# A change to a kernel

A Trainium2 kernel in Tile for eight cores. Each change is traced through the code before it is run; then its result is given, and at the end why.

## The inputs

From the reference program:

~~~python
kernel_name = 'mk_prb_d1_jaxref_r4_a5c8c1'
~~~

The reference program's inputs, by name, type and shape, before any split over the cores:

~~~text
L0_attn_x: bfloat16 [8, 1024, 256]
L0_attn_Wq: bfloat16 [256, 1024]
L0_attn_bq: bfloat16 [1024]
L0_attn_Wkv: bfloat16 [256, 256]
L0_attn_bkv: bfloat16 [256]
L0_attn_Wo: bfloat16 [1024, 256]
L0_ffn_W_r: bfloat16 [256, 256]
L0_ffn_W_k: bfloat16 [256, 256]
L0_ffn_W_v: bfloat16 [256, 256]
L0_ffn_mu_r: bfloat16 [256]
L0_ffn_mu_k: bfloat16 [256]
~~~

## The kernel

This version passes the check below.

~~~python
import math
import numpy as np
import concourse.bass as bass
import concourse.tile as tile
from concourse import mybir
from concourse.kernels.custom_comms.operand import get_peer_info
from concourse.kernels.custom_comms.mesh import tile_mesh_allgather_device
from concourse.libnrt import ArmIdentity
BF16 = mybir.dt.bfloat16
I32 = mybir.dt.int32
F32 = mybir.dt.float32
ACTF = mybir.ActivationFunctionType
ALU = mybir.AluOpType
PE, ACT, DVE, POOL, SP = (
    mybir.EngineType.PE,
    mybir.EngineType.Activation,
    mybir.EngineType.DVE,
    mybir.EngineType.Pool,
    mybir.EngineType.SP,
)
T, E, H, D = 1024, 256, 8, 128
NT = T // 128
SCALE = 1.0 / math.sqrt(D)
EPS = 1e-5
HGROUPS = [(0, 3), (3, 3), (6, 2)]
REC_LO, REC_HI = 1e-25, 1e25
SENDS = [(0, 2), (2, 2), (4, 2), (6, 1), (7, 1)]
def input_shard_spec():
    return {"L0_attn_x": (("core_a", "core_b", "hbm"), None, None)}
def _pe_table():
    pos = np.arange(T, dtype=np.float32)[:, None]
    inv = np.exp(-math.log(10000.0) * np.arange(0, D, 2, dtype=np.float32) / D).astype(np.float32)
    ang = pos * inv[None, :]
    pe = np.zeros((T, D), np.float32)
    pe[:, 0::2] = np.sin(ang)
    pe[:, 1::2] = np.cos(ang)
    return np.ascontiguousarray(pe.T)
def _core_table():
    arms = [ArmIdentity(k, n=512) for k in range(512)]
    return {(a.pa.node_id, a.logical % 128): a.pa for a in arms}
def kernel(tc: tile.TileContext, ins: dict, outs: list) -> None:
    import ml_dtypes
    nc = tc.nc
    out = outs[0]
    x = ins["L0_attn_x"][0]
    cores = _core_table()
    pe_np = _pe_table().astype(ml_dtypes.bfloat16)
    pe_dram = nc.inline_tensor(pe_np, name="pe_table")
    from contextlib import ExitStack
    with ExitStack() as es:
        cst = es.enter_context(tc.sbuf_pool(name="cst", bufs=1))
        wrk = es.enter_context(tc.sbuf_pool(name="wrk", bufs=2))
        pts = es.enter_context(tc.sbuf_pool(name="pts", bufs=6))
        ps_s = es.enter_context(tc.psum_pool(name="ps_s", bufs=2))
        ps_o = es.enter_context(tc.psum_pool(name="ps_o", bufs=2))
        ps_m = es.enter_context(tc.psum_pool(name="ps_m", bufs=2))
        x_sb = cst.tile([128, NT, E], BF16, name="x_sb")
        xr_ = x.rearrange("(t p) e -> p t e", p=128)
        nc.sync.dma_start(out=x_sb[:, 0:4, :], in_=xr_[:, 0:4, :])
        wkv = cst.tile([128, 2, 256], BF16, name="wkv")
        nc.scalar.dma_start(out=wkv[:], in_=ins["L0_attn_Wkv"].rearrange("(c p) n -> p c n", p=128))
        wq = cst.tile([128, 2, H * D], BF16, name="wq")
        nc.scalar.dma_start(out=wq[:], in_=ins["L0_attn_Wq"].rearrange("(c p) n -> p c n", p=128))
        pe = cst.tile([128, T], BF16, name="pe")
        nc.sync.dma_start(out=pe[:], in_=pe_dram[:, :])
        nc.sync.dma_start(out=x_sb[:, 4:8, :], in_=xr_[:, 4:8, :])
        bq = cst.tile([128, H], BF16, name="bq")
        nc.gpsimd.dma_start(out=bq[:], in_=ins["L0_attn_bq"].rearrange("(h d) -> d h", d=D))
        bkv = cst.tile([128, 2], BF16, name="bkv")
        nc.gpsimd.dma_start(out=bkv[:], in_=ins["L0_attn_bkv"].rearrange("(c d) -> d c", d=D))
        bv = cst.tile([128, D], BF16, name="bv")
        nc.gpsimd.dma_start(out=bv[:], in_=ins["L0_attn_bkv"][D : 2 * D].partition_broadcast(128))
        mu = cst.tile([128, 2, 2], BF16, name="mu")
        nc.gpsimd.dma_start(out=mu[:, 0, :], in_=ins["L0_ffn_mu_r"].rearrange("(c d) -> d c", d=128))
        nc.gpsimd.dma_start(out=mu[:, 1, :], in_=ins["L0_ffn_mu_k"].rearrange("(c d) -> d c", d=128))
        wffn = cst.tile([128, 3, 2, 256], BF16, name="wffn")
        for i, nme in enumerate(("L0_ffn_W_r", "L0_ffn_W_k", "L0_ffn_W_v")):
            nc.sync.dma_start(out=wffn[:, i], in_=ins[nme].rearrange("(c p) n -> p c n", p=128))
        wo = cst.tile([128, H, E], BF16, name="wo")
        nc.sync.dma_start(out=wo[:], in_=ins["L0_attn_Wo"].rearrange("(h d) e -> d h e", d=D))
        ident = cst.tile([128, 128], BF16, name="ident")
        nc.gpsimd.memset(ident[:], 1.0)
        nc.gpsimd.affine_select(
            out=ident[:], in_=ident[:], pattern=[[-1, 128]], compare_op=ALU.is_equal,
            fill=0.0, base=0, channel_multiplier=1,
        )
        xT = cst.tile([128, 2, T + 2], BF16, name="xT")
        nc.vector.memset(xT[:, :, 0:1], 0.0)
        vaug = cst.tile([128, NT, D + 1], BF16, name="vaug")
        nc.vector.memset(vaug[:, :, D : D + 1], 1.0)
        recv = []
        for i, (q0, n) in enumerate(SENDS):
            r = cst.tile([128, 8, n * E], BF16, name=f"recv{i}")
            nc.gpsimd.memset(r[:].bitcast(F32), 0.0)
            recv.append(r)
        recs = cst.tile([128, NT * H], F32, name="recs")
        ones = cst.tile([128, 128], BF16, name="ones")
        nc.vector.memset(ones[:], 1.0)
        flag = cst.tile([128, 1], I32, name="flag")
        flags = cst.tile([128, 8, 1], I32, name="flags")
        mine = [cst.tile([128, n * E], BF16, name=f"mine{i}") for i, (q0, n) in enumerate(SENDS)]
        mv = cst.tile([128, NT, 2], F32, name="mv")
        rstd = cst.tile([128, NT], F32, name="rstd")
        kT = cst.tile([128, T], BF16, name="kT")
        qT = cst.tile([128, H, T], BF16, name="qT")
        y = cst.tile([128, NT, E], F32, name="y")
        wT = cst.tile([128, 3, 2, 256], BF16, name="wT")
        def ln_half(hf):
            t0 = hf * 4
            for t in range(t0, t0 + 4):
                st = wrk.tile([128, 6], F32, name="st", bufs=4)
                nc.vector.bn_stats(out=st[:], in_=x_sb[:, t, :])
                nc.vector.bn_aggr(out=mv[:, t, :], in_=st[:])
            lv = wrk.tile([128, 4], F32, name="lv")
            nc.vector.tensor_scalar(lv[:], mv[:, t0 : t0 + 4, 1], EPS, None, ALU.add)
            nc.scalar.activation(lv[:], lv[:], ACTF.Ln)
            nc.scalar.activation(rstd[:, t0 : t0 + 4], lv[:], ACTF.Exp, scale=-0.5)
            pt = ps_m.tile([128, 2, 512], BF16, name="m")
            for t in range(t0, t0 + 4):
                xn = wrk.tile([128, E], BF16, name="xn", bufs=4)
                nc.vector.tensor_scalar(
                    xn[:], x_sb[:, t, :], mv[:, t, 0:1], rstd[:, t : t + 1], ALU.subtract, ALU.mult
                )
                for c in range(2):
                    nc.tensor.transpose(
                        pt[:, c, (t - t0) * 128 : (t - t0 + 1) * 128], xn[:, c * 128 : (c + 1) * 128], ident[:]
                    )
            nc.scalar.copy(out=xT[:, :, 1 + hf * 512 : 1 + (hf + 1) * 512], in_=pt[:])
        def kv_half(hf):
            cs = slice(hf * 512, (hf + 1) * 512)
            pk = ps_m.tile([128, 512], F32, name="m")
            for c in range(2):
                nc.tensor.matmul(
                    pk[:], wkv[:, c, 0:D], xT[:, c, 1 + hf * 512 : 1 + (hf + 1) * 512], start=c == 0, stop=c == 1
                )
            nc.vector.scalar_tensor_tensor(kT[:, cs], pk[:], bkv[:, 0:1], pe[:, cs], ALU.add, ALU.add)
            pv = ps_m.tile([128, 4, D], F32, name="m")
            for i in range(4):
                t = hf * 4 + i
                for c in range(2):
                    nc.tensor.matmul(
                        pv[:, i, :], xT[:, c, 1 + t * 128 : 1 + (t + 1) * 128], wkv[:, c, D : 2 * D],
                        start=c == 0, stop=c == 1,
                    )
            nc.vector.tensor_tensor(
                vaug[:, hf * 4 : hf * 4 + 4, 0:D], pv[:], bv[:].unsqueeze(1).to_broadcast([128, 4, D]), ALU.add
            )
        def q_half(hf, h):
            cs = slice(hf * 512, (hf + 1) * 512)
            pq = ps_m.tile([128, 512], F32, name="m")
            for c in range(2):
                nc.tensor.matmul(
                    pq[:], wq[:, c, h * D : (h + 1) * D], xT[:, c, 1 + hf * 512 : 1 + (hf + 1) * 512],
                    start=c == 0, stop=c == 1,
                )
            nc.vector.scalar_tensor_tensor(qT[:, h, cs], pq[:], bq[:, h : h + 1], pe[:, cs], ALU.add, ALU.add)
        def w_transpose(i):
            pt = ps_m.tile([128, 2, 256], BF16, name="m")
            for do in range(2):
                for c in range(2):
                    nc.tensor.transpose(
                        pt[:, c, do * 128 : (do + 1) * 128], wffn[:, i, do, c * 128 : (c + 1) * 128], ident[:]
                    )
            if i == 2:
                nc.scalar.mul(out=wT[:, i], in_=pt[:], mul=0.5)
            else:
                nc.scalar.copy(out=wT[:, i], in_=pt[:])
        mixes = {}
        def mix(hf):
            a = hf * 512
            d = wrk.tile([128, 2, 512], BF16, name="dx")
            nc.gpsimd.tensor_tensor(d[:], xT[:, :, 1 + a : 513 + a], xT[:, :, a : 512 + a], ALU.subtract)
            res = []
            for i in range(2):
                m = wrk.tile([128, 2, 512], BF16, name=f"mix{i}")
                for c in range(2):
                    nc.vector.scalar_tensor_tensor(
                        m[:, c, :], d[:, c, :], mu[:, i, c : c + 1], xT[:, c, a : 512 + a], ALU.mult, ALU.add
                    )
                res.append(m)
            mixes[hf] = res
        def ffn_half(hf):
            xr, xk = mixes[hf]
            ka = wrk.tile([128, 2, 512], BF16, name="ka")
            for dc in range(2):
                pk = ps_m.tile([128, 512], F32, name="m")
                for c in range(2):
                    nc.tensor.matmul(
                        pk[:], wT[:, 1, c, dc * 128 : (dc + 1) * 128], xk[:, c, :], start=c == 0, stop=c == 1
                    )
                rk = wrk.tile([128, 512], BF16, name="rk")
                nc.scalar.activation(rk[:], pk[:], ACTF.Relu)
                nc.gpsimd.tensor_tensor(ka[:, dc, :], rk[:], rk[:], ALU.mult)
            for tp in range(2):
                pr = ps_m.tile([128, 2, E], F32, name="m")
                for i in range(2):
                    tt = tp * 2 + i
                    for c in range(2):
                        nc.tensor.matmul(
                            pr[:, i, :], xr[:, c, tt * 128 : (tt + 1) * 128], wT[:, 0, c, :], start=c == 0, stop=c == 1
                        )
                th = wrk.tile([128, 2, E], BF16, name="th")
                nc.scalar.activation(th[:], pr[:], ACTF.Tanh, scale=0.5)
                pv = ps_m.tile([128, 2, E], F32, name="m")
                for i in range(2):
                    tt = tp * 2 + i
                    for c in range(2):
                        nc.tensor.matmul(
                            pv[:, i, :], ka[:, c, tt * 128 : (tt + 1) * 128], wT[:, 2, c, :], start=c == 0, stop=c == 1
                        )
                tg = hf * 4 + tp * 2
                nc.vector.scalar_tensor_tensor(y[:, tg : tg + 2, :], th[:], 1.0, pv[:], ALU.add, ALU.mult)
                nc.gpsimd.tensor_tensor(y[:, tg : tg + 2, :], y[:, tg : tg + 2, :], x_sb[:, tg : tg + 2, :], ALU.add)
        zero_reg = nc.gpsimd.to_reg(0.0)
        ots = {}
        def attn(qt):
            OT = wrk.tile([128, H, 128], BF16, name="OT", bufs=3)
            nj = qt + 1
            for h0, nh in HGROUPS:
                o = ps_o.tile([128, 3, D + 1], F32, name="o")
                first = True
                for j0 in range(0, nj, 2):
                    jn = min(2, nj - j0)
                    s = ps_s.tile([128, 2, 512], F32, name="s")
                    for jj in range(jn):
                        j = j0 + jj
                        nc.tensor.matmul(
                            s[:, jj, 0 : nh * 128], kT[:, j * 128 : (j + 1) * 128],
                            qT[:, h0 : h0 + nh, qt * 128 : (qt + 1) * 128], start=True, stop=True,
                        )
                    p = pts.tile([128, 2, 3 * 128], BF16, name="p")
                    nc.scalar.activation(p[:, 0:jn, 0 : nh * 128], s[:, 0:jn, 0 : nh * 128], ACTF.Exp, scale=SCALE)
                    if j0 + jn == nj:
                        dg = p[:, jn - 1, 0 : nh * 128]
                        nc.gpsimd.affine_select(
                            out=dg, in_=dg, pattern=[[0, nh], [1, 128]], compare_op=ALU.is_ge,
                            fill=zero_reg, base=0, channel_multiplier=-1,
                        )
                    for jj in range(jn):
                        j = j0 + jj
                        for hh in range(nh):
                            nc.tensor.matmul(
                                o[:, hh, :], p[:, jj, hh * 128 : (hh + 1) * 128], vaug[:, j, :],
                                start=first, stop=j == nj - 1, skip_group_check=True,
                            )
                            first = False
                rec = recs[:, qt * H + h0 : qt * H + h0 + nh]
                nc.vector.reciprocal(rec, o[:, 0:nh, D])
                on = wrk.tile([128, 3, D], BF16, name="on", bufs=3)
                nc.vector.tensor_tensor(
                    on[:, 0:nh, :], o[:, 0:nh, 0:D], rec.unsqueeze(2).to_broadcast([128, nh, D]), ALU.mult
                )
                pt = ps_m.tile([128, 3, 128], BF16, name="m")
                for hh in range(nh):
                    nc.tensor.transpose(pt[:, hh, :], on[:, hh, :], ident[:])
                nc.vector.tensor_copy(OT[:, h0 : h0 + nh, :], pt[:, 0:nh, :])
            ots[qt] = OT
        def fin(qt):
            OT = ots[qt]
            po = ps_m.tile([128, E], F32, name="m")
            for h in range(H):
                nc.tensor.matmul(po[:], OT[:, h, :], wo[:, h, :], start=h == 0, stop=h == H - 1)
            for i, (q0, n) in enumerate(SENDS):
                if q0 <= qt < q0 + n:
                    k = qt - q0
                    nc.vector.tensor_tensor(mine[i][:, k * E : (k + 1) * E], po[:], y[:, qt, :], ALU.add)
        def check_rows():
            cl = wrk.tile([128, NT * H], F32, name="cl", bufs=1)
            nc.vector.tensor_scalar(cl[:], recs[:], REC_LO, REC_HI, ALU.max, ALU.min)
            ne = wrk.tile([128, NT * H], BF16, name="ne", bufs=1)
            nc.vector.tensor_tensor(ne[:], recs[:], cl[:], ALU.not_equal)
            pc = ps_m.tile([128, NT * H], F32, name="m")
            nc.tensor.matmul(pc[:], ones[:], ne[:], start=True, stop=True)
            with nc.allow_low_precision("row counts are small integers"):
                nc.vector.tensor_reduce(out=flag[:], in_=pc[:], axis=mybir.AxisListType.X, op=ALU.max)
            cc.remote_dma_broadcast_einops(
                flags[:], flag[:], remote_sem=cc.sems[len(SENDS)], repeat="R p f -> S p R f"
            )
        def safe_path():
            mask = cst.tile([128, 1920], F32, name="sf_mask")
            nc.gpsimd.memset(mask[:], 0.0)
            nc.gpsimd.affine_select(
                out=mask[:], in_=mask[:], pattern=[[-1, 1920]], compare_op=ALU.is_ge,
                fill=-1e30, base=896, channel_multiplier=1,
            )
            mine_all = cst.tile([128, NT * E], BF16, name="sf_mine")
            every = cst.tile([128, 8, NT * E], BF16, name="sf_every")
            with tc.For_i(0, NT, 1) as qi:
                with tc.For_i(0, H, 1) as hi:
                    sc = cst.tile([128, T], F32, name="sf_sc")
                    for c in range(2):
                        ps = ps_m.tile([128, 512], F32, name="m")
                        nc.tensor.matmul(
                            ps[:], qT[:, bass.ds(hi, 1), bass.ds(qi * 128, 128)].rearrange("p a b -> p (a b)"),
                            kT[:, c * 512 : (c + 1) * 512], start=True, stop=True,
                        )
                        nc.vector.tensor_tensor(
                            sc[:, c * 512 : (c + 1) * 512], ps[:],
                            mask[:, bass.ds(896 + c * 512 - qi * 128, 512)], ALU.add,
                        )
                    mx = cst.tile([128, 1], F32, name="sf_mx")
                    nc.vector.tensor_reduce(out=mx[:], in_=sc[:], axis=mybir.AxisListType.X, op=ALU.max)
                    nc.vector.tensor_scalar(mx[:], mx[:], -SCALE, None, ALU.mult)
                    pr = cst.tile([128, T], BF16, name="sf_p")
                    den = cst.tile([128, 1], F32, name="sf_den")
                    nc.scalar.activation(pr[:], sc[:], ACTF.Exp, bias=mx[:], scale=SCALE, accum_out=den[:])
                    nc.vector.reciprocal(den[:], den[:])
                    tp = ps_m.tile([128, NT, 128], BF16, name="m")
                    for j in range(NT):
                        nc.tensor.transpose(tp[:, j, :], pr[:, j * 128 : (j + 1) * 128], ident[:])
                    pT = cst.tile([128, NT, 128], BF16, name="sf_pT")
                    nc.vector.tensor_copy(pT[:], tp[:])
                    o = ps_m.tile([128, D], F32, name="m")
                    for j in range(NT):
                        nc.tensor.matmul(o[:], pT[:, j, :], vaug[:, j, 0:D], start=j == 0, stop=j == NT - 1)
                    on = cst.tile([128, D], BF16, name="sf_on")
                    nc.vector.tensor_scalar(on[:], o[:], den[:], None, ALU.mult)
                    to = ps_m.tile([128, 128], BF16, name="m")
                    nc.tensor.transpose(to[:], on[:], ident[:])
                    oT = cst.tile([128, 128], BF16, name="sf_oT")
                    nc.vector.tensor_copy(oT[:], to[:])
                    po = ps_m.tile([128, E], F32, name="m")
                    nc.tensor.matmul(
                        po[:], oT[:], wo[:, bass.ds(hi, 1), :].rearrange("p a b -> p (a b)"), start=True, stop=True
                    )
                    yq = y[:, bass.ds(qi, 1), :].rearrange("p a b -> p (a b)")
                    nc.vector.tensor_tensor(yq, yq, po[:], ALU.add)
            nc.vector.tensor_copy(mine_all[:], y[:].rearrange("p a b -> p (a b)"))
            tile_mesh_allgather_device(
                tc, every[:], mine_all[:], "R p f -> S p R f", replica_groups=[list(range(8))]
            )
            for t in range(NT):
                nc.sync.dma_start(
                    out=out.rearrange("b (t p) e -> p b t e", p=128)[:, :, t, :],
                    in_=every[:, :, t * E : (t + 1) * E],
                )
        with tc.collective(
            replica_groups=[list(range(8))], shared_outs=[r[:] for r in recv] + [flags[:]], sems=len(SENDS) + 1
        ) as cc:
            def send(i):
                q0, n = SENDS[i]
                for arm in tc.SwitchCoreId([POOL]):
                    rank = arm.logical % 8
                    base = arm.logical % 128 - rank
                    me = cores[(arm.pa.node_id, arm.logical % 128)]
                    if rank == 0:
                        total = 0
                        for r in range(1, 8):
                            src = cores[(arm.pa.node_id, base + r)]
                            total += bin(get_peer_info(src, me).peer_dma_mask).count("1")
                        if i == 0:
                            cc.wait_entry_barrier(synchronizes=[])
                        cc.wait_inc(cc.sems[i], total, acquire=[recv[i][:]])
                    else:
                        tgt = cores[(arm.pa.node_id, base)]
                        info = get_peer_info(me, tgt)
                        cc.remote_dma(
                            recv[i][:, rank, :], mine[i][:], remote_sem=cc.sems[i],
                            pid=info.peer_pid, routing_id=info.peer_routing_id,
                            dma_engine_mask=info.peer_dma_mask,
                        )
                ov = out.rearrange("b (t p) e -> p b t e", p=128)
                nc.sync.dma_start(
                    out=ov[:, 0, q0 : q0 + n, :], in_=mine[i][:].rearrange("p (t e) -> p t e", t=n)
                )
                for t in range(n):
                    nc.sync.dma_start(
                        out=ov[:, 1:8, q0 + t, :], in_=recv[i][:, 1:8, t * E : (t + 1) * E]
                    )
            ln_half(0)
            kv_half(0)
            for h in range(H):
                q_half(0, h)
            ln_half(1)
            attn(0)
            kv_half(1)
            for i in range(3):
                w_transpose(i)
            mix(0)
            attn(1)
            ffn_half(0)
            fin(0)
            fin(1)
            send(0)
            attn(2)
            for h in range(4):
                q_half(1, h)
            fin(2)
            attn(3)
            for h in range(4, 8):
                q_half(1, h)
            fin(3)
            send(1)
            mix(1)
            attn(4)
            ffn_half(1)
            fin(4)
            attn(5)
            fin(5)
            send(2)
            attn(6)
            fin(6)
            send(3)
            attn(7)
            check_rows()
            fin(7)
            send(4)
            cc.wait_inc(cc.sems[len(SENDS)], 16, acquire=[flags[:]])
        any_bad = cst.tile([128, 1], I32, name="any_bad")
        with nc.allow_low_precision("integer maximum of row counts"):
            nc.vector.tensor_reduce(out=any_bad[:], in_=flags[:, :, 0], axis=mybir.AxisListType.X, op=ALU.max)
        bad = nc.values_load(any_bad[0:1, 0:1])
        with tc.If(bad > 0, preferred_fallthrough_block=False):
            safe_path()
~~~

## The check

Each version is built for the chip and then run in the instruction-level simulator with its race detector on. The run must end, and the outputs must be finite and agree with the reference within bounds. A version can fail by a data race, a semaphore race, a deadlock, NaN or inf, wrong values, a read of memory that it has not written, or a refusal by the build. The simulator fills memory that was never written with NaN and refuses most reads of bytes that still belong to an earlier tile. Tile gives a tile its slot at its first write; tiles of one tag take their slots in the order in which the code first writes them, while other ready work may be reordered; a deadlock over slots is found when the kernel is built. The race detector takes semaphore waits and drains, with what follows from them, as order. Queue order serves between TensorE's matmuls and transposes, except in the row-tile case below; on another engine it does not order a compute instruction's write after an earlier compute instruction's read, whatever the distance. It also counts as data races, when nothing orders them, two engines on one PSUM bank and 32-partition quadrant, reads included; two matmuls from different row tiles of one tiling mode into one bank and quadrant; and two Pool instructions in which different Q7 cores both read or both write the same 16 partitions, the cores being counted from each operand's start partition. A wait on an engine's compute instruction covers its earlier compute instructions. Most reads of SBUF or PSUM bytes last written under another tensor's name are refused, padding included.

## Change 1, to the kernel above

~~~diff
--- before.py
+++ after.py
@@ -24,7 +24,8 @@
 EPS = 1e-5
 HGROUPS = [(0, 3), (3, 3), (6, 2)]
 REC_LO, REC_HI = 1e-25, 1e25
-SENDS = [(0, 2), (2, 2), (4, 2), (6, 1), (7, 1)]
+ORDER = [1, 2, 3, 4, 5, 6, 7, 0]
+SENDS = [(1, 2), (3, 2), (5, 2), (7, 1), (0, 1)]
 def input_shard_spec():
     return {"L0_attn_x": (("core_a", "core_b", "hbm"), None, None)}
 def _pe_table():
@@ -50,40 +51,43 @@
     with ExitStack() as es:
         cst = es.enter_context(tc.sbuf_pool(name="cst", bufs=1))
         wrk = es.enter_context(tc.sbuf_pool(name="wrk", bufs=2))
-        pts = es.enter_context(tc.sbuf_pool(name="pts", bufs=6))
+        pts = es.enter_context(tc.sbuf_pool(name="pts", bufs=8))
         ps_s = es.enter_context(tc.psum_pool(name="ps_s", bufs=2))
         ps_o = es.enter_context(tc.psum_pool(name="ps_o", bufs=2))
         ps_m = es.enter_context(tc.psum_pool(name="ps_m", bufs=2))
         x_sb = cst.tile([128, NT, E], BF16, name="x_sb")
         xr_ = x.rearrange("(t p) e -> p t e", p=128)
-        nc.sync.dma_start(out=x_sb[:, 0:4, :], in_=xr_[:, 0:4, :])
         wkv = cst.tile([128, 2, 256], BF16, name="wkv")
-        nc.scalar.dma_start(out=wkv[:], in_=ins["L0_attn_Wkv"].rearrange("(c p) n -> p c n", p=128))
         wq = cst.tile([128, 2, H * D], BF16, name="wq")
-        nc.scalar.dma_start(out=wq[:], in_=ins["L0_attn_Wq"].rearrange("(c p) n -> p c n", p=128))
         pe = cst.tile([128, T], BF16, name="pe")
+        rows = cst.tile([16, 128], BF16, name="rows")
+        bv = cst.tile([128, D], BF16, name="bv")
+        wffn = cst.tile([128, 3, 2, 256], BF16, name="wffn")
+        wo = cst.tile([128, H, E], BF16, name="wo")
+        nc.sync.dma_start(out=x_sb[:, 0:2, :], in_=xr_[:, 0:2, :])
+        nc.scalar.dma_start(out=x_sb[:, 2:4, :], in_=xr_[:, 2:4, :])
+        nc.sync.dma_start(out=wkv[:], in_=ins["L0_attn_Wkv"].rearrange("(c p) n -> p c n", p=128))
+        nc.scalar.dma_start(out=rows[0:8, :], in_=ins["L0_attn_bq"].rearrange("(h d) -> h d", d=D))
         nc.sync.dma_start(out=pe[:], in_=pe_dram[:, :])
+        nc.scalar.dma_start(out=rows[8:10, :], in_=ins["L0_attn_bkv"].rearrange("(c d) -> c d", d=D))
+        nc.sync.dma_start(out=wq[:], in_=ins["L0_attn_Wq"].rearrange("(c p) n -> p c n", p=128))
+        nc.scalar.dma_start(out=rows[10:12, :], in_=ins["L0_ffn_mu_r"].rearrange("(c d) -> c d", d=128))
         nc.sync.dma_start(out=x_sb[:, 4:8, :], in_=xr_[:, 4:8, :])
-        bq = cst.tile([128, H], BF16, name="bq")
-        nc.gpsimd.dma_start(out=bq[:], in_=ins["L0_attn_bq"].rearrange("(h d) -> d h", d=D))
-        bkv = cst.tile([128, 2], BF16, name="bkv")
-        nc.gpsimd.dma_start(out=bkv[:], in_=ins["L0_attn_bkv"].rearrange("(c d) -> d c", d=D))
-        bv = cst.tile([128, D], BF16, name="bv")
-        nc.gpsimd.dma_start(out=bv[:], in_=ins["L0_attn_bkv"][D : 2 * D].partition_broadcast(128))
-        mu = cst.tile([128, 2, 2], BF16, name="mu")
-        nc.gpsimd.dma_start(out=mu[:, 0, :], in_=ins["L0_ffn_mu_r"].rearrange("(c d) -> d c", d=128))
-        nc.gpsimd.dma_start(out=mu[:, 1, :], in_=ins["L0_ffn_mu_k"].rearrange("(c d) -> d c", d=128))
-        wffn = cst.tile([128, 3, 2, 256], BF16, name="wffn")
+        nc.scalar.dma_start(out=rows[12:14, :], in_=ins["L0_ffn_mu_k"].rearrange("(c d) -> c d", d=128))
         for i, nme in enumerate(("L0_ffn_W_r", "L0_ffn_W_k", "L0_ffn_W_v")):
             nc.sync.dma_start(out=wffn[:, i], in_=ins[nme].rearrange("(c p) n -> p c n", p=128))
-        wo = cst.tile([128, H, E], BF16, name="wo")
         nc.sync.dma_start(out=wo[:], in_=ins["L0_attn_Wo"].rearrange("(h d) e -> d h e", d=D))
+        ones = cst.tile([128, 128], BF16, name="ones")
+        nc.vector.memset(ones[:], 1.0)
+        warm = cst.tile([128, 512], BF16, name="warm")
+        nc.vector.memset(warm[:], 0.0)
+        nc.vector.memset(rows[:], 0.0)
         ident = cst.tile([128, 128], BF16, name="ident")
-        nc.gpsimd.memset(ident[:], 1.0)
         nc.gpsimd.affine_select(
-            out=ident[:], in_=ident[:], pattern=[[-1, 128]], compare_op=ALU.is_equal,
+            out=ident[:], in_=ones[:], pattern=[[-1, 128]], compare_op=ALU.is_equal,
             fill=0.0, base=0, channel_multiplier=1,
         )
+        nc.gpsimd.dma_start(out=bv[:], in_=ins["L0_attn_bkv"][D : 2 * D].partition_broadcast(128))
         xT = cst.tile([128, 2, T + 2], BF16, name="xT")
         nc.vector.memset(xT[:, :, 0:1], 0.0)
         vaug = cst.tile([128, NT, D + 1], BF16, name="vaug")
@@ -91,11 +95,9 @@
         recv = []
         for i, (q0, n) in enumerate(SENDS):
             r = cst.tile([128, 8, n * E], BF16, name=f"recv{i}")
-            nc.gpsimd.memset(r[:].bitcast(F32), 0.0)
+            (nc.vector if i < 2 else nc.gpsimd).memset(r[:].bitcast(F32), 0.0)
             recv.append(r)
         recs = cst.tile([128, NT * H], F32, name="recs")
-        ones = cst.tile([128, 128], BF16, name="ones")
-        nc.vector.memset(ones[:], 1.0)
         flag = cst.tile([128, 1], I32, name="flag")
         flags = cst.tile([128, 8, 1], I32, name="flags")
         mine = [cst.tile([128, n * E], BF16, name=f"mine{i}") for i, (q0, n) in enumerate(SENDS)]
@@ -105,35 +107,46 @@
         qT = cst.tile([128, H, T], BF16, name="qT")
         y = cst.tile([128, NT, E], F32, name="y")
         wT = cst.tile([128, 3, 2, 256], BF16, name="wT")
-        def ln_half(hf):
-            t0 = hf * 4
-            for t in range(t0, t0 + 4):
+        cols = cst.tile([128, 16], F32, name="cols")
+        def warm_up(n):
+            pw = ps_m.tile([128, 512], F32, name="m")
+            for _ in range(n):
+                nc.tensor.matmul(pw[:], warm[:, 0:128], warm[:], start=True, stop=True)
+        def ln_stats(t0):
+            for t in (t0, t0 + 1):
                 st = wrk.tile([128, 6], F32, name="st", bufs=4)
                 nc.vector.bn_stats(out=st[:], in_=x_sb[:, t, :])
                 nc.vector.bn_aggr(out=mv[:, t, :], in_=st[:])
-            lv = wrk.tile([128, 4], F32, name="lv")
-            nc.vector.tensor_scalar(lv[:], mv[:, t0 : t0 + 4, 1], EPS, None, ALU.add)
-            nc.scalar.activation(lv[:], lv[:], ACTF.Ln)
-            nc.scalar.activation(rstd[:, t0 : t0 + 4], lv[:], ACTF.Exp, scale=-0.5)
-            pt = ps_m.tile([128, 2, 512], BF16, name="m")
-            for t in range(t0, t0 + 4):
-                xn = wrk.tile([128, E], BF16, name="xn", bufs=4)
+            nc.gpsimd.tensor_scalar(rstd[:, t0 : t0 + 2], mv[:, t0 : t0 + 2, 1], EPS, -0.5, ALU.add, ALU.pow)
+            res = []
+            for t in (t0, t0 + 1):
+                xn = wrk.tile([128, E], BF16, name="xn", bufs=8)
                 nc.vector.tensor_scalar(
                     xn[:], x_sb[:, t, :], mv[:, t, 0:1], rstd[:, t : t + 1], ALU.subtract, ALU.mult
                 )
+                res.append(xn)
+            return res
+        def ln_transpose(t0, xns):
+            pt = ps_m.tile([128, 2, 256], BF16, name="m")
+            for i, xn in enumerate(xns):
                 for c in range(2):
                     nc.tensor.transpose(
-                        pt[:, c, (t - t0) * 128 : (t - t0 + 1) * 128], xn[:, c * 128 : (c + 1) * 128], ident[:]
-                    )
-            nc.scalar.copy(out=xT[:, :, 1 + hf * 512 : 1 + (hf + 1) * 512], in_=pt[:])
-        def kv_half(hf):
+                        pt[:, c, i * 128 : (i + 1) * 128], xn[:, c * 128 : (c + 1) * 128], ident[:]
+                    )
+            nc.scalar.copy(out=xT[:, :, 1 + t0 * 128 : 1 + (t0 + 2) * 128], in_=pt[:])
+        def bias_cols():
+            pt = ps_m.tile([128, 16], BF16, name="m")
+            nc.tensor.transpose(pt[:], rows[:], ident[0:16, 0:16])
+            nc.scalar.copy(out=cols[:], in_=pt[:])
+        def k_half(hf):
             cs = slice(hf * 512, (hf + 1) * 512)
             pk = ps_m.tile([128, 512], F32, name="m")
             for c in range(2):
                 nc.tensor.matmul(
                     pk[:], wkv[:, c, 0:D], xT[:, c, 1 + hf * 512 : 1 + (hf + 1) * 512], start=c == 0, stop=c == 1
                 )
-            nc.vector.scalar_tensor_tensor(kT[:, cs], pk[:], bkv[:, 0:1], pe[:, cs], ALU.add, ALU.add)
+            nc.vector.scalar_tensor_tensor(kT[:, cs], pk[:], cols[:, 8:9], pe[:, cs], ALU.add, ALU.add)
+        def v_half(hf):
             pv = ps_m.tile([128, 4, D], F32, name="m")
             for i in range(4):
                 t = hf * 4 + i
@@ -153,7 +166,7 @@
                     pq[:], wq[:, c, h * D : (h + 1) * D], xT[:, c, 1 + hf * 512 : 1 + (hf + 1) * 512],
                     start=c == 0, stop=c == 1,
                 )
-            nc.vector.scalar_tensor_tensor(qT[:, h, cs], pq[:], bq[:, h : h + 1], pe[:, cs], ALU.add, ALU.add)
+            nc.vector.scalar_tensor_tensor(qT[:, h, cs], pq[:], cols[:, h : h + 1], pe[:, cs], ALU.add, ALU.add)
         def w_transpose(i):
             pt = ps_m.tile([128, 2, 256], BF16, name="m")
             for do in range(2):
@@ -165,7 +178,7 @@
                 nc.scalar.mul(out=wT[:, i], in_=pt[:], mul=0.5)
             else:
                 nc.scalar.copy(out=wT[:, i], in_=pt[:])
-        mixes = {}
+        mixes, kacts, tanhs = {}, {}, {}
         def mix(hf):
             a = hf * 512
             d = wrk.tile([128, 2, 512], BF16, name="dx")
@@ -175,95 +188,47 @@
                 m = wrk.tile([128, 2, 512], BF16, name=f"mix{i}")
                 for c in range(2):
                     nc.vector.scalar_tensor_tensor(
-                        m[:, c, :], d[:, c, :], mu[:, i, c : c + 1], xT[:, c, a : 512 + a], ALU.mult, ALU.add
+                        m[:, c, :], d[:, c, :], cols[:, 10 + 2 * i + c : 11 + 2 * i + c],
+                        xT[:, c, a : 512 + a], ALU.mult, ALU.add,
                     )
                 res.append(m)
             mixes[hf] = res
-        def ffn_half(hf):
-            xr, xk = mixes[hf]
-            ka = wrk.tile([128, 2, 512], BF16, name="ka")
-            for dc in range(2):
-                pk = ps_m.tile([128, 512], F32, name="m")
+            kacts[hf] = wrk.tile([128, 2, 512], BF16, name="ka")
+        def ffn_k(hf, dc):
+            xk, ka = mixes[hf][1], kacts[hf]
+            pk = ps_m.tile([128, 512], F32, name="m")
+            for c in range(2):
+                nc.tensor.matmul(
+                    pk[:], wT[:, 1, c, dc * 128 : (dc + 1) * 128], xk[:, c, :], start=c == 0, stop=c == 1
+                )
+            rk = wrk.tile([128, 512], BF16, name="rk")
+            nc.scalar.activation(rk[:], pk[:], ACTF.Relu)
+            nc.gpsimd.tensor_tensor(ka[:, dc, :], rk[:], rk[:], ALU.mult)
+        def ffn_r(hf, tp):
+            xr = mixes[hf][0]
+            pr = ps_m.tile([128, 2, E], F32, name="m")
+            for i in range(2):
+                tt = tp * 2 + i
                 for c in range(2):
                     nc.tensor.matmul(
-                        pk[:], wT[:, 1, c, dc * 128 : (dc + 1) * 128], xk[:, c, :], start=c == 0, stop=c == 1
-                    )
-                rk = wrk.tile([128, 512], BF16, name="rk")
-                nc.scalar.activation(rk[:], pk[:], ACTF.Relu)
-                nc.gpsimd.tensor_tensor(ka[:, dc, :], rk[:], rk[:], ALU.mult)
-            for tp in range(2):
-                pr = ps_m.tile([128, 2, E], F32, name="m")
-                for i in range(2):
-                    tt = tp * 2 + i
-                    for c in range(2):
-                        nc.tensor.matmul(
-                            pr[:, i, :], xr[:, c, tt * 128 : (tt + 1) * 128], wT[:, 0, c, :], start=c == 0, stop=c == 1
-                        )
-                th = wrk.tile([128, 2, E], BF16, name="th")
-                nc.scalar.activation(th[:], pr[:], ACTF.Tanh, scale=0.5)
-                pv = ps_m.tile([128, 2, E], F32, name="m")
-                for i in range(2):
-                    tt = tp * 2 + i
-                    for c in range(2):
-                        nc.tensor.matmul(
-                            pv[:, i, :], ka[:, c, tt * 128 : (tt + 1) * 128], wT[:, 2, c, :], start=c == 0, stop=c == 1
-                        )
-                tg = hf * 4 + tp * 2
-                nc.vector.scalar_tensor_tensor(y[:, tg : tg + 2, :], th[:], 1.0, pv[:], ALU.add, ALU.mult)
-                nc.gpsimd.tensor_tensor(y[:, tg : tg + 2, :], y[:, tg : tg + 2, :], x_sb[:, tg : tg + 2, :], ALU.add)
+                        pr[:, i, :], xr[:, c, tt * 128 : (tt + 1) * 128], wT[:, 0, c, :], start=c == 0, stop=c == 1
+                    )
+            th = wrk.tile([128, 2, E], BF16, name="th", bufs=4)
+            nc.scalar.activation(th[:], pr[:], ACTF.Tanh, scale=0.5)
+            tanhs[hf, tp] = th
+        def ffn_v(hf, tp):
+            ka, th = kacts[hf], tanhs[hf, tp]
+            pv = ps_m.tile([128, 2, E], F32, name="m")
+            for i in range(2):
+                tt = tp * 2 + i
+                for c in range(2):
+                    nc.tensor.matmul(
+                        pv[:, i, :], ka[:, c, tt * 128 : (tt + 1) * 128], wT[:, 2, c, :], start=c == 0, stop=c == 1
+                    )
+            tg = hf * 4 + tp * 2
+            nc.vector.scalar_tensor_tensor(y[:, tg : tg + 2, :], th[:], 1.0, pv[:], ALU.add, ALU.mult)
+            nc.gpsimd.tensor_tensor(y[:, tg : tg + 2, :], y[:, tg : tg + 2, :], x_sb[:, tg : tg + 2, :], ALU.add)
         zero_reg = nc.gpsimd.to_reg(0.0)
-        ots = {}
-        def attn(qt):
-            OT = wrk.tile([128, H, 128], BF16, name="OT", bufs=3)
-            nj = qt + 1
-            for h0, nh in HGROUPS:
-                o = ps_o.tile([128, 3, D + 1], F32, name="o")
-                first = True
-                for j0 in range(0, nj, 2):
-                    jn = min(2, nj - j0)
-                    s = ps_s.tile([128, 2, 512], F32, name="s")
-                    for jj in range(jn):
-                        j = j0 + jj
-                        nc.tensor.matmul(
-                            s[:, jj, 0 : nh * 128], kT[:, j * 128 : (j + 1) * 128],
-                            qT[:, h0 : h0 + nh, qt * 128 : (qt + 1) * 128], start=True, stop=True,
-                        )
-                    p = pts.tile([128, 2, 3 * 128], BF16, name="p")
-                    nc.scalar.activation(p[:, 0:jn, 0 : nh * 128], s[:, 0:jn, 0 : nh * 128], ACTF.Exp, scale=SCALE)
-                    if j0 + jn == nj:
-                        dg = p[:, jn - 1, 0 : nh * 128]
-                        nc.gpsimd.affine_select(
-                            out=dg, in_=dg, pattern=[[0, nh], [1, 128]], compare_op=ALU.is_ge,
-                            fill=zero_reg, base=0, channel_multiplier=-1,
-                        )
-                    for jj in range(jn):
-                        j = j0 + jj
-                        for hh in range(nh):
-                            nc.tensor.matmul(
-                                o[:, hh, :], p[:, jj, hh * 128 : (hh + 1) * 128], vaug[:, j, :],
-                                start=first, stop=j == nj - 1, skip_group_check=True,
-                            )
-                            first = False
-                rec = recs[:, qt * H + h0 : qt * H + h0 + nh]
-                nc.vector.reciprocal(rec, o[:, 0:nh, D])
-                on = wrk.tile([128, 3, D], BF16, name="on", bufs=3)
-                nc.vector.tensor_tensor(
-                    on[:, 0:nh, :], o[:, 0:nh, 0:D], rec.unsqueeze(2).to_broadcast([128, nh, D]), ALU.mult
-                )
-                pt = ps_m.tile([128, 3, 128], BF16, name="m")
-                for hh in range(nh):
-                    nc.tensor.transpose(pt[:, hh, :], on[:, hh, :], ident[:])
-                nc.vector.tensor_copy(OT[:, h0 : h0 + nh, :], pt[:, 0:nh, :])
-            ots[qt] = OT
-        def fin(qt):
-            OT = ots[qt]
-            po = ps_m.tile([128, E], F32, name="m")
-            for h in range(H):
-                nc.tensor.matmul(po[:], OT[:, h, :], wo[:, h, :], start=h == 0, stop=h == H - 1)
-            for i, (q0, n) in enumerate(SENDS):
-                if q0 <= qt < q0 + n:
-                    k = qt - q0
-                    nc.vector.tensor_tensor(mine[i][:, k * E : (k + 1) * E], po[:], y[:, qt, :], ALU.add)
         def check_rows():
             cl = wrk.tile([128, NT * H], F32, name="cl", bufs=1)
             nc.vector.tensor_scalar(cl[:], recs[:], REC_LO, REC_HI, ALU.max, ALU.min)
@@ -338,7 +303,8 @@
             replica_groups=[list(range(8))], shared_outs=[r[:] for r in recv] + [flags[:]], sems=len(SENDS) + 1
         ) as cc:
             def send(i):
-                q0, n = SENDS[i]
+                if i < len(SENDS):
+                    q0, n = SENDS[i]
                 for arm in tc.SwitchCoreId([POOL]):
                     rank = arm.logical % 8
                     base = arm.logical % 128 - rank
@@ -350,8 +316,9 @@
                             total += bin(get_peer_info(src, me).peer_dma_mask).count("1")
                         if i == 0:
                             cc.wait_entry_barrier(synchronizes=[])
-                        cc.wait_inc(cc.sems[i], total, acquire=[recv[i][:]])
-                    else:
+                        else:
+                            cc.wait_inc(cc.sems[i - 1], total, acquire=[recv[i - 1][:]])
+                    elif i < len(SENDS):
                         tgt = cores[(arm.pa.node_id, base)]
                         info = get_peer_info(me, tgt)
                         cc.remote_dma(
@@ -360,51 +327,178 @@
                             dma_engine_mask=info.peer_dma_mask,
                         )
                 ov = out.rearrange("b (t p) e -> p b t e", p=128)
-                nc.sync.dma_start(
-                    out=ov[:, 0, q0 : q0 + n, :], in_=mine[i][:].rearrange("p (t e) -> p t e", t=n)
-                )
-                for t in range(n):
+                if i < len(SENDS):
                     nc.sync.dma_start(
-                        out=ov[:, 1:8, q0 + t, :], in_=recv[i][:, 1:8, t * E : (t + 1) * E]
-                    )
-            ln_half(0)
-            kv_half(0)
-            for h in range(H):
-                q_half(0, h)
-            ln_half(1)
-            attn(0)
-            kv_half(1)
+                        out=ov[:, 0, q0 : q0 + n, :], in_=mine[i][:].rearrange("p (t e) -> p t e", t=n)
+                    )
+                if i > 0:
+                    q0, n = SENDS[i - 1]
+                    for t in range(n):
+                        nc.sync.dma_start(
+                            out=ov[:, 1:8, q0 + t, :], in_=recv[i - 1][:, 1:8, t * E : (t + 1) * E]
+                        )
+            fill = []
+            done = set()
+            def run(key):
+                if key in done:
+                    return 0
+                done.add(key)
+                for dep in tasks[key][2]:
+                    run(dep)
+                tasks[key][0]()
+                return tasks[key][1]
+            tasks = {}
+            def task(key, cost, fn, deps=()):
+                tasks[key] = (fn, cost, list(deps))
+            xns = {}
+            for hf in range(2):
+                x01, x23 = hf * 4, hf * 4 + 2
+                for t0 in (x01, x23):
+                    task(("x", t0), 512, lambda t0=t0: (xns.__setitem__(t0, ln_stats(t0)), ln_transpose(t0, xns[t0])))
+                task(("k", hf), 1024, lambda hf=hf: k_half(hf), [("x", x01), ("x", x23)])
+                task(("v", hf), 1024, lambda hf=hf: v_half(hf), [("x", x01), ("x", x23)])
+                for h in range(H):
+                    task(("q", hf, h), 1024, lambda hf=hf, h=h: q_half(hf, h), [("x", x01), ("x", x23)])
+                task(("mix", hf), 0, lambda hf=hf: mix(hf), [("x", x01), ("x", x23)])
+                for dc in range(2):
+                    task(("fk", hf, dc), 1024, lambda hf=hf, dc=dc: ffn_k(hf, dc), [("w", 1), ("mix", hf)])
+                for tp in range(2):
+                    task(("fr", hf, tp), 1024, lambda hf=hf, tp=tp: ffn_r(hf, tp), [("w", 0), ("mix", hf)])
+                    task(
+                        ("fv", hf, tp), 1024, lambda hf=hf, tp=tp: ffn_v(hf, tp),
+                        [("w", 2), ("fk", hf, 0), ("fk", hf, 1), ("fr", hf, tp)],
+                    )
             for i in range(3):
-                w_transpose(i)
-            mix(0)
-            attn(1)
-            ffn_half(0)
-            fin(0)
-            fin(1)
-            send(0)
-            attn(2)
-            for h in range(4):
-                q_half(1, h)
-            fin(2)
-            attn(3)
-            for h in range(4, 8):
-                q_half(1, h)
-            fin(3)
-            send(1)
-            mix(1)
-            attn(4)
-            ffn_half(1)
-            fin(4)
-            attn(5)
-            fin(5)
-            send(2)
-            attn(6)
-            fin(6)
-            send(3)
-            attn(7)
+                task(("w", i), 512, lambda i=i: w_transpose(i))
+            task("cols", 16, bias_cols)
+            ffn = lambda hf: [("fk", hf, 0), ("fk", hf, 1), ("fr", hf, 0), ("fr", hf, 1), ("fv", hf, 0), ("fv", hf, 1)]
+            plan = {
+                1: [("q", 0, h) for h in range(3, 8)] + [("x", 4), ("x", 6)],
+                2: [("k", 1), ("v", 1), ("w", 1), ("w", 0), ("w", 2), ("mix", 0)] + [("q", 1, h) for h in range(0, 2)],
+                3: ffn(0) + [("q", 1, h) for h in range(2, 8)],
+                4: [("mix", 1)],
+                5: ffn(1)[:3],
+                6: ffn(1)[3:],
+                7: [],
+                0: [],
+            }
+            S_units, PV_units = [], []
+            for qt in ORDER:
+                nj = qt + 1
+                js = [list(range(j, min(j + 2, nj))) for j in range(0, nj, 2)]
+                for g in range(len(HGROUPS)):
+                    us = [(qt, g, tuple(j)) for j in js]
+                    S_units += [us[-1]] + us[:-1]
+                    PV_units += us
+            ptile, otile, ots, onts, pos = {}, {}, {}, {}, [0]
+            post = []
+            def emit_s(u):
+                qt, g, js = u
+                h0, nh = HGROUPS[g]
+                hf = qt // 4
+                for h in range(h0, h0 + nh):
+                    pos[0] += run(("q", hf, h))
+                for j in js:
+                    pos[0] += run(("k", j // 4))
+                s = ps_s.tile([128, 2, 512], F32, name="s")
+                p = pts.tile([128, 2, 3 * 128], BF16, name="p")
+                n, jn = nh * 128, len(js)
+                for jj, j in enumerate(js):
+                    nc.tensor.matmul(
+                        s[:, jj, 0:n], kT[:, j * 128 : (j + 1) * 128],
+                        qT[:, h0 : h0 + nh, qt * 128 : (qt + 1) * 128], start=True, stop=True,
+                    )
+                nc.scalar.activation(p[:, 0:jn, 0:n], s[:, 0:jn, 0:n], ACTF.Exp, scale=SCALE)
+                if js[-1] == qt:
+                    dg = p[:, jn - 1, 0:n]
+                    nc.gpsimd.affine_select(
+                        out=dg, in_=dg, pattern=[[0, nh], [1, 128]], compare_op=ALU.is_ge,
+                        fill=zero_reg, base=0, channel_multiplier=-1,
+                    )
+                ptile[u] = p
+                pos[0] += jn * n
+            def emit_pv(u):
+                qt, g, js = u
+                h0, nh = HGROUPS[g]
+                for j in js:
+                    pos[0] += run(("v", j // 4))
+                if js[0] == 0:
+                    otile[qt, g] = ps_o.tile([128, 3, D + 1], F32, name="o")
+                o, p = otile[qt, g], ptile.pop(u)
+                for jj, j in enumerate(js):
+                    for hh in range(nh):
+                        nc.tensor.matmul(
+                            o[:, hh, :], p[:, jj, hh * 128 : (hh + 1) * 128], vaug[:, j, :],
+                            start=j == 0 and hh == 0, stop=j == qt, skip_group_check=True,
+                        )
+                pos[0] += len(js) * nh * 129
+                if js[-1] == qt:
+                    rec = recs[:, qt * H + h0 : qt * H + h0 + nh]
+                    nc.vector.reciprocal(rec, o[:, 0:nh, D])
+                    on = wrk.tile([128, 3, D], BF16, name="on", bufs=3)
+                    nc.vector.tensor_tensor(
+                        on[:, 0:nh, :], o[:, 0:nh, 0:D], rec.unsqueeze(2).to_broadcast([128, nh, D]), ALU.mult
+                    )
+                    onts[qt, g] = on
+                    post.append((pos[0] + 1800, lambda: transpose_o(qt, g)))
+            def transpose_o(qt, g):
+                h0, nh = HGROUPS[g]
+                if g == 0:
+                    ots[qt] = wrk.tile([128, H, 128], BF16, name="OT", bufs=3)
+                OT, on = ots[qt], onts.pop((qt, g))
+                pt = ps_m.tile([128, 3, 128], BF16, name="m")
+                for hh in range(nh):
+                    nc.tensor.transpose(pt[:, hh, :], on[:, hh, :], ident[:])
+                nc.vector.tensor_copy(OT[:, h0 : h0 + nh, :], pt[:, 0:nh, :])
+                pos[0] += nh * 128
+                if g == len(HGROUPS) - 1:
+                    post.append((pos[0] + 1000, lambda: fin(qt)))
+            def fin(qt):
+                OT = ots[qt]
+                po = ps_m.tile([128, E], F32, name="m")
+                for h in range(H):
+                    nc.tensor.matmul(po[:], OT[:, h, :], wo[:, h, :], start=h == 0, stop=h == H - 1)
+                pos[0] += H * E
+                run(("fv", qt // 4, 0)), run(("fv", qt // 4, 1))
+                for i, (q0, n) in enumerate(SENDS):
+                    if q0 <= qt < q0 + n:
+                        k = qt - q0
+                        nc.vector.tensor_tensor(mine[i][:, k * E : (k + 1) * E], po[:], y[:, qt, :], ALU.add)
+                        sent[i] = sent.get(i, 0) + 1
+                        if sent[i] == n:
+                            send(i)
+            sent = {}
+            def drain_post(force=False):
+                while post and (force or post[0][0] <= pos[0]):
+                    post.pop(0)[1]()
+            with tc.manual_schedule(engines={PE}):
+                warm_up(8)
+                run(("x", 0))
+                run(("x", 2))
+                run("cols")
+                run(("k", 0))
+                run(("v", 0))
+                for h in range(3):
+                    run(("q", 0, h))
+                LA = 3
+                si = 0
+                seg_units = {qt: [u for u in PV_units if u[0] == qt] for qt in ORDER}
+                for qt in ORDER:
+                    items = list(plan[qt])
+                    us = seg_units[qt]
+                    for n, u in enumerate(us):
+                        k = PV_units.index(u)
+                        while si < min(len(S_units), k + LA + 1):
+                            emit_s(S_units[si])
+                            si += 1
+                        drain_post()
+                        want = (len(plan[qt]) * (n + 1) + len(us) - 1) // len(us)
+                        while len(plan[qt]) - len(items) < want:
+                            pos[0] += run(items.pop(0))
+                        emit_pv(u)
+                drain_post(True)
             check_rows()
-            fin(7)
-            send(4)
+            send(len(SENDS))
             cc.wait_inc(cc.sems[len(SENDS)], 16, acquire=[flags[:]])
         any_bad = cst.tile([128, 1], I32, name="any_bad")
         with nc.allow_low_precision("integer maximum of row counts"):
~~~

### Trace

1. Hunks in order.
 - `SENDS` becomes `(1,2),(3,2),(5,2),(7,1),(0,1)`, with a matching `ORDER`.
 - `pts` goes from 6 to 8 buffers. Loads move between queues. The tile `rows` [16,128] replaces `bq`, `bkv` and `mu`; `ones`, `warm` and `rows` are memset by VectorE; `ident` is built from `ones`.
 - `recv0` and `recv1` are zeroed by VectorE.
 - Layer norm works on pairs of tiles, with `rstd` from a GpSimd `pow`. `cols` comes from a transpose of `rows`. `k_half` and `v_half` are split.
 - The FFN splits into `ffn_k`, `ffn_r` and `ffn_v`. `send(i)` now receives slot i-1.
 - A task list emits S and PV units under `tc.manual_schedule(engines={PE})`.

2. PSUM space. `s` is [128,2,512] F32, 2 banks, times 2 gives 4. `o` is 3*129*4 = 1548 bytes, one bank, times 2 gives 2. Tag `m` never exceeds 2048 bytes, times 2 gives 2. The total is 8 banks, which is exactly what there is.

3. `rows`: who writes it, and in what order? The code issues `nc.scalar.dma_start(out=rows[0:8, :], ...)`, then rows 8:10, 10:12 and 12:14. Only after these, and after the FFN and `wo` loads, comes `nc.vector.memset(rows[:], 0.0)`. The memset covers partitions 0 to 15, so it overlaps all four loads. Is this a race? Tile tracks write-after-write on a tile and makes the later write wait for the earlier ones, so VectorE waits for the four DMA completions. No race arises, but the order is fixed: data first, zeros second.

4. Does anything write `rows` again? The only later use is `nc.tensor.transpose(pt[:], rows[:], ident[0:16, 0:16])` in `bias_cols`. It reads 16 partitions of 128 values and writes [128,16], which is legal in shape and dtype. Every one of the 2048 values read was last written by the memset, partitions 14 and 15 included. So `cols` is 0.0 in all 16 columns. The read is of written bytes and finite.

5. Consequence. `cols[:, 8:9]` was the k bias, `cols[:, h : h + 1]` the q bias, and `cols[:, 10 + 2 * i + c : ...]` the mix factors (10, 11 for r; 12, 13 for k). The column indices themselves are right. With zeros, `m = d * 0 + xT[:, c, a : 512 + a]`, so both mixes become the previous row alone. The FFN gate and key then use the shifted sequence instead of the blend, and q and k lose their biases. `bv` is loaded separately and is intact. Whether the drawn biases or mix factors are nonzero rests on `setup_float32`, whose lines are left out. If they are nonzero, the output is finite and wrong.

6. Lookahead: can `pts` run out? For qt=7 the S order within a group is u3,u0,u1,u2, while PV takes u0,u1,u2,u3. At PV index k, S is emitted through k+3. For k=u0 all four of its group are out. At most four or so tiles await PV, below 8. `u3` is written first and released last in its group, but eight slots cover that. For qt=1, `js` has one unit per group, so S and PV orders coincide. Closed.

7. `on` has 3 buffers and its transposes are delayed by 1800 counts. At the end, after qt=7 group 2, the three units of qt=0 add only 387+387+258 counts, since S is already emitted. Four `on` tiles can then be outstanding. Does PE wait in a circle? The fourth `on` write waits for the transpose of the first; PE reaches it after PV of (0,2), which needs only an `o` slot. Those slots free when the second and earlier `on` tiles are written. The cycle does not close.

8. `fin(qt)` holds `po` in tag `m` while `run(("fv", ...))` may emit `pk`, `pr` and `pv`. These can cycle through the other `m` slot as each is evacuated by Relu, Tanh or the VectorE product; `po` is released after `y`. Slots come from a free pool, so no circle shows. `th` has four buffers for four tiles, and `ka` two for two.

9. Closures: `lambda: transpose_o(qt, g)` and `lambda: fin(qt)` each capture the locals of their own call, and the loop tasks bind defaults. No late binding error.

10. Sends. `sent[i] == n` fires after qt=2, 4, 6, 7 and 0, so i runs 0 to 4, followed by `send(5)`. Rank 0 does the entry barrier at i=0, then waits on `cc.sems[0]` up to `cc.sems[4]`, each once, with the same `total`. The other ranks issue i=0 to 4 and skip i=5. Each `recv[i-1]` is read out after its wait. For i=5, `q0, n` come from `SENDS[4]`. Row indices `q0 + t` match `mine` column k.

11. New operands. GpSimd `tensor_scalar` reads `mv` and writes `rstd`, both SBUF. `affine_select` reads `ones`, memset beforehand. The warm-up reads a memset tile, and its `pw` is never read. The Trainium skill's rule that GpSimd cannot touch PSUM is not broken.

12. Weighing. Space, slots, semaphores and operand legality show no fault. The memset of `rows` after its loads is certain on every schedule, because the dependency fixes it, and it erases the q and k biases and both mix factors. It fails the comparison unless the hidden draw makes all of those zero, which is unlikely for mix factors. The expected first failure is finite, wrong outputs.

Verdict before the run: it gives wrong values (chance of passing: 14 in 100).

### Result

The version was refused by the build.

~~~text
AssertionError: tensor_scalar on nc.gpsimd: op0=add and op1=pow must each be one of bypass, add, subtract, mult, max, min, is_equal, is_gt, is_ge, is_le, is_lt, the Pool engine's TENSOR_SCALAR op set (neuron-cc: NCC_IXCG966 "Instruction engine check failed (Pool)"; a bit-vector op pair is a Vector-engine-only form there, NCC_IBIR766). not_equal and the bit-vector ops run on nc.vector.tensor_scalar; divide, pow, mod and abs_max on neither engine's tensor_scalar
~~~

## Trying a fix

The message names tensor_scalar on nc.gpsimd with op0=add and op1=pow; pow is outside the Pool engine's list. Only ln_stats issues this, in the line the change added: rstd from mv[:, t0 : t0 + 2, 1] with EPS and -0.5. The repair must supply (var + EPS) to the power -0.5 without pow in a tensor_scalar. VectorE is no refuge, because the message says that neither engine's tensor_scalar has it. The earlier form does serve: VectorE adds EPS into lv, then ScalarE takes Ln and Exp with scale=-0.5, now over two columns. Steps 3 to 5 hold as well: the memset of rows follows its four loads and erases them. It would show once the build passes, so it moves ahead of the loads.

~~~diff
--- before.py
+++ after.py
@@ -65,4 +65,5 @@
         wffn = cst.tile([128, 3, 2, 256], BF16, name="wffn")
         wo = cst.tile([128, H, E], BF16, name="wo")
+        nc.vector.memset(rows[:], 0.0)
         nc.sync.dma_start(out=x_sb[:, 0:2, :], in_=xr_[:, 0:2, :])
         nc.scalar.dma_start(out=x_sb[:, 2:4, :], in_=xr_[:, 2:4, :])
@@ -82,5 +83,4 @@
         warm = cst.tile([128, 512], BF16, name="warm")
         nc.vector.memset(warm[:], 0.0)
-        nc.vector.memset(rows[:], 0.0)
         ident = cst.tile([128, 128], BF16, name="ident")
         nc.gpsimd.affine_select(
@@ -118,5 +118,8 @@
                 nc.vector.bn_stats(out=st[:], in_=x_sb[:, t, :])
                 nc.vector.bn_aggr(out=mv[:, t, :], in_=st[:])
-            nc.gpsimd.tensor_scalar(rstd[:, t0 : t0 + 2], mv[:, t0 : t0 + 2, 1], EPS, -0.5, ALU.add, ALU.pow)
+            lv = wrk.tile([128, 2], F32, name="lv")
+            nc.vector.tensor_scalar(lv[:], mv[:, t0 : t0 + 2, 1], EPS, None, ALU.add)
+            nc.scalar.activation(lv[:], lv[:], ACTF.Ln)
+            nc.scalar.activation(rstd[:, t0 : t0 + 2], lv[:], ACTF.Exp, scale=-0.5)
             res = []
             for t in (t0, t0 + 1):
~~~

No pow remains, and every operation now used for rstd stood in the passing kernel. The lv tag adds two slots of two fp32 values, each free after its Exp. With the memset first, cols holds the real biases and mix factors, and rows 14 and 15 stay zero. The build stopped before the manual PE schedule was traced in full, so a slot deadlock or a refusal over the sends inside it is the main remaining risk. Chance of passing: 66 in 100.

The patched version passed the check.

The run confirms that the patched version builds and agrees with the reference in the simulator; it was not run on a chip. It does not prove the `rows` move alone, since both edits ran together. The statement above that the `rows` defect would show once the build passes depends on the draw in `setup_float32`, whose lines are left out: it shows only if a q or k bias or a mix factor there is nonzero. The patch cures the refusal and gives up the GpSimd form of `rstd`: ScalarE does that work again. Transposing only the 14 loaded rows, and copying only their 14 columns into `cols`, would also serve for `rows`, with no memset.

## Why change 1 failed

The rule comes from the build's message: on GpSimd, each of the two ops of a `tensor_scalar` must belong to that engine's set for the instruction, wherever the operands lie. Before the change only VectorE issued `tensor_scalar`, with no power among its ops, and the power was formed on ScalarE from `ACTF.Ln` and `ACTF.Exp`.

For `rows` the rule is the write order that step 3 gives: the later of two overlapping writes stands. The old kernel loaded `bq`, `bkv` and `mu` directly and zeroed none of them.

On a chip. The build refuses this version, so no program exists and nothing reaches a chip.

The trace in hindsight. Step 11 went wrong. It quoted none of the operation codes and passed the GpSimd `tensor_scalar` because `mv` and `rstd` lie in SBUF; it assumed that a legal memory makes a legal instruction. The printed call put a new op pair on a new engine, in place of a VectorE add and two ScalarE activations. That replacement was the sign to test each op against the engine's set.

Steps 3 to 5 found a second defect, and the patched version moves that memset ahead of the loads. What it would have done to the outputs in its old place was not run, since the build refused first and the patched version mended both. Step 12 ranked it first because step 11 had cleared the operands; its statement that operand legality shows no fault, and the first failure that it expected, are false for the same reason.

Step 7 holds: after the last qt=7 unit the three qt=0 units add 387+387+258 = 1032 counts, which is below the delay of 1800, so four `on` tiles can be outstanding before the forced drain.

To carry over. When a change moves arithmetic to another engine's `tensor_scalar`, check each of `op0` and `op1` against the ops that engine accepts for that instruction, apart from where the operands lie.
